# A change to a kernel

A Trainium2 kernel in raw Bass. Each change is traced through the code before it is run; then its result is given, and at the end why.

## The inputs

From the reference program:

~~~python
kernel_name = 'mk_prb_d1_jaxref_r8_88ab10'
_drawn_inputs = setup_inputs
def setup_inputs(seed: int=0):
    np.random.seed(seed)
    _w = jnp.asarray
    def _L0_attn_setup():
        import jax, jax.numpy as jnp
        import numpy as np
        N_HEAD = 16
        D_MODEL = 256
        key = jax.random.key(seed)
        ks = jax.random.split(key, 9)
        B, T, C = (2, 256, D_MODEL)
        s = 1.0 / np.sqrt(C)
        return {'idx': jax.random.normal(ks[0], (B, T, C), dtype=jnp.float32), 'Wq': jax.random.normal(ks[1], (C, C), dtype=jnp.float32) * s, 'bq': jnp.zeros((C,), dtype=jnp.float32), 'Wk': jax.random.normal(ks[2], (C, C), dtype=jnp.float32) * s, 'bk': jnp.zeros((C,), dtype=jnp.float32), 'Wv': jax.random.normal(ks[3], (C, C), dtype=jnp.float32) * s, 'bv': jnp.zeros((C,), dtype=jnp.float32), 'Wo': jax.random.normal(ks[4], (C, C), dtype=jnp.float32) * s, 'bo': jnp.zeros((C,), dtype=jnp.float32)}
    _L0_attn_in = _L0_attn_setup()
    def _L0_ffn_setup():
        import jax, jax.numpy as jnp
        import numpy as np
        NUM_EXPERTS = 8
        TOP_K = 2
        HIDDEN = 256
        INTER = 256
        SWIGLU_LIMIT = 7.0
        BATCH, SEQ = (4, 256)
        key = jax.random.key(seed)
        k0, k1, k2, k3, k4 = jax.random.split(key, 5)
        x = jax.random.normal(k0, (BATCH, SEQ, HIDDEN), jnp.float32)
        Wr = jax.random.normal(k1, (HIDDEN, NUM_EXPERTS), jnp.float32) * 0.02
        Wg = jax.random.normal(k2, (NUM_EXPERTS, HIDDEN, INTER), jnp.float32) * 0.02
        Wu = jax.random.normal(k3, (NUM_EXPERTS, HIDDEN, INTER), jnp.float32) * 0.02
        Wd = jax.random.normal(k4, (NUM_EXPERTS, INTER, HIDDEN), jnp.float32) * 0.02
        return {'hidden_states': x, 'Wr': Wr, 'Wg': Wg, 'Wu': Wu, 'Wd': Wd}
    _L0_ffn_in = _L0_ffn_setup()
    _d = {'L0_attn_idx': _L0_attn_in['idx'], 'L0_attn_Wq': _L0_attn_in['Wq'], 'L0_attn_bq': _L0_attn_in['bq'], 'L0_attn_Wk': _L0_attn_in['Wk'], 'L0_attn_bk': _L0_attn_in['bk'], 'L0_attn_Wv': _L0_attn_in['Wv'], 'L0_attn_bv': _L0_attn_in['bv'], 'L0_attn_Wo': _L0_attn_in['Wo'], 'L0_attn_bo': _L0_attn_in['bo'], 'L0_ffn_Wr': _L0_ffn_in['Wr'], 'L0_ffn_Wg': _L0_ffn_in['Wg'], 'L0_ffn_Wu': _L0_ffn_in['Wu'], 'L0_ffn_Wd': _L0_ffn_in['Wd']}
    _x0 = _d['L0_attn_idx']
    _d['L0_attn_idx'] = jax.random.normal(jax.random.fold_in(jax.random.key(seed), 1), (4, 1024, 256), dtype=_x0.dtype)
    del _x0
    return _d
def setup_inputs(seed=0):
    import zlib
    import numpy as np
    out = dict(_drawn_inputs(seed))
    spreads = {'L0_attn_bq': (0.0, 0.72),
     'L0_attn_bk': (0.0, 0.8),
     'L0_attn_bv': (0.0, 0.1),
     'L0_attn_bo': (0.0, 0.1)}
    factors = {'L0_ffn_Wr': 5.54, 'L0_ffn_Wg': 4.828, 'L0_ffn_Wu': 4.769, 'L0_ffn_Wd': 4.777}
    for name, (base, spread) in spreads.items():
        noise = np.random.default_rng([zlib.crc32(name.encode()), seed]).standard_normal(out[name].shape)
        drawn = base * np.exp(spread * noise) if base else spread * noise
        out[name] = jnp.asarray(drawn.astype(out[name].dtype))
    for name, factor in factors.items():
        out[name] = (out[name] * factor).astype(out[name].dtype)
    return out
~~~

## The kernel

This version passes the check below. Parts that the changes do not touch are left out, as marked.

~~~python
from contextlib import ExitStack
import numpy as np
import concourse.bass as bass
from concourse import mybir
F32 = mybir.dt.float32
F32R = mybir.dt.float32r
BF16 = mybir.dt.bfloat16
U32 = mybir.dt.uint32
ACT = mybir.ActivationFunctionType
ALU = mybir.AluOpType
AX = mybir.AxisListType
P = 128
B, T, C = 4, 1024, 256
H, D = 16, 16
E, I = 8, 256
# ... lines 16 to 18 left out
KC = C // P
TILES = B * T // P
SUP = 4
SW = SUP * P
NSUP = TILES // SUP
HG = 4
NG = H // HG
GROUPS = B * NG
GC = HG * D
QT = T // P
SCALE = 1.0 / D ** 0.5
VW = 32
Q_PARTS = [0, 0, 0, 1, 1, 2]
K_PARTS = [0, 1, 2, 0, 1, 0]
# ... lines 33 to 41 stand in the diff
    engine.wait_ge(semaphore, value)
def wait_alone(engine, semaphore, value, passed):
    if isinstance(value, int) and value <= 0:
        return
    engine.wait_ge(semaphore, value)
    engine.sem_inc(passed, 1)
def semaphores(nc, stack, names):
    return [stack.enter_context(nc.semaphore(n)) for n in names.split()]
def setup_phase(nc, m, a):
    with ExitStack() as stack:
        w_raw = stack.enter_context(nc.sbuf_tensor("w_raw", [P, KC, 4 * C + E], F32))
        loaded, built, hi_ready, lo_ready = semaphores(
# ... lines 54 to 63 stand in the diff
            for n, v in enumerate((a["bv"], a["bo"])):
                sp.dma_start(m["row_bias"][:, n, :], v.rearrange("(o c) -> o c", o=1).broadcast_to([P, C])).then_inc(loaded, 16)
        @block.scalar
        def _(act):
# ... lines 68 to 74 left out
            nc.vector.tensor_tensor(m["w_lo"][:], w_raw[:], m["w_hi"][:].bitcast(F32), ALU.subtract).then_inc(lo_ready, 1)
        @block.gpsimd
        def _(pool):
# ... lines 78 to 84 left out
            nc.gpsimd.affine_select(out=m["mask_b"][:], in_=m["mask_b"][:], compare_op=ALU.is_ge, fill=MASKED,
                                    base=0, pattern=[[-1, P]], channel_multiplier=1)
# ... lines 87 to 89 left out
            for par in range(2):
                nc.gpsimd.memset(m["v_ext"][:, par, :, :, D:D + 1], 1.0).then_inc(built, 1)
def project_phase(nc, m, x, xn_dram, parts_dram, slots_dram):
# ... lines 93 to 99 stand in the diff
        std, rstd = sb("std", [P, 2, SUP]), sb("rstd", [P, 2, SUP])
        ps_xt, ps_qk, ps_v = ps("ps_xt", [P, KC, SW]), ps("ps_qk", [P, 2, KC, SW]), ps("ps_v", [P, 2, 512])
        (stats_ready, mv_ready, std_ready, rstd_ready, xn_ready, xt_in_psum, hi_ready, lo_ready, qk_in_psum,
# ... lines 103 to 111 stand in the diff
        x_view = x.rearrange("b (n j p) c -> p (b n) j c", p=P, j=SUP)
        xn_view = xn_dram.rearrange("(n j p) c -> p n j c", p=P, j=SUP)
        parts_view = parts_dram.rearrange("r a b (k p) (h t) -> r a k h p b t", p=P, t=SW)
        units = [(q, k) for q in range(2) for k in range(KC)]
        PARTS_STORED = 16 * 3 * len(units)
        def rounds(engine, body):
            body(0, False)
            with engine.Fori(1, NSUP // 2 - 1) as it:
                body(it, False)
# ... lines 121 to 134 stand in the diff
                            sp.dma_start(parts_view[r, q, k, par][:, bass.ds(it, 1)],
                                         part[:, par, r, q, k].rearrange("p (o t) -> p o t", o=1)).then_inc(stored[par], 16)
# ... lines 137 to 144 left out
        def _(act):
            def hi(n, par):
# ... lines 147 to 152 stand in the diff
                    if not last:
                        root(n + 2, par)
                    if not (last and par):
                        hi(n + 1, 1 - par)
                    for u, (q, k) in enumerate(units):
                        act.wait_ge(qk_in_psum, 4 * n + u + 1)
# ... lines 159 to 164 stand in the diff
            rounds(act, body)
        @block.vector
        def _(dve):
# ... lines 168 to 217 left out
                normalise(n, n, 0)
            lo(0, 0)
# ... lines 220 to 242 stand in the diff
            def transposes(n, par):
                pe.wait_ge(xn_ready, n + 1)
                wait(pe, lo_ready, n)
# ... lines 246 to 274 left out
        sb = lambda name, shape, dt=F32: stack.enter_context(nc.sbuf_tensor(name, shape, dt))
        ps = lambda name, shape: stack.enter_context(nc.psum_tensor(name, shape, F32))
        cell = [P, TILES, E]
        order, left, first, second, t0 = (sb(n, cell) for n in ("order", "left", "first", "second", "t0"))
# ... lines 279 to 282 left out
        number, owner = sb("number", [P, MOE_TILES, E]), sb("owners", [P, MOE_TILES])
# ... lines 284 to 358 left out
                link(nc.vector.tensor_copy(m["slot"][:, n], total[:]))
            link(tt(number[:], per_expert(start[:, 3], MOE_TILES), number[:], ALU.is_le))
            link(nc.vector.tensor_reduce(owner[:], number[:, :, 1:], AX.X, ALU.add))
            link(nc.vector.tensor_copy(m["owner"][:], owner[:]))
STEPS = [(half, i) for half in range(2) for i in range(4 * (half + 1))]
DIAGONAL = [s for s, (half, i) in enumerate(STEPS) if i >= 4 * half]
LAG = 2
# ... lines 366 to 372 stand in the diff
BEFORE_ROWS = RING.index(("rows", 0, 0))
ROWS_PLACE = 14
RING_PLACE = {r: "end" for r in RING}
# ... lines 376 to 382 stand in the diff
        sb = lambda name, shape, dt=F32: stack.enter_context(nc.sbuf_tensor(name, shape, dt))
        ps = lambda name, shape: stack.enter_context(nc.psum_tensor(name, shape, F32))
        prob, heads_out = sb("prob", [P, P_SETS, HG, SW]), sb("heads_out", [P, 2, SW])
        neg_max, max_part = sb("neg_max", [P, 2, HG, QT]), sb("max_part", [HG * QT, 2, 3, P], BF16)
# ... lines 387 to 397 stand in the diff
        rows_view = xn_dram.rearrange("(n j p) c -> p n j c", p=P, j=2)
        block = stack.enter_context(nc.Block())
        q_stack, k_stack, v_ext, attn = m["q_stack"], m["k_stack"], m["v_ext"], m["attn"]
# ... lines 401 to 409 left out
        def group_pairs(it, g):
            return NG // 2 * it + g // 2
# ... lines 412 to 426 left out
        def _(sp):
# ... lines 428 to 431 left out
            def max_rows(k2, g):
                sp.wait_ge(split_ready, k2)
                for r in range(3):
                    sp.dma_start(q_stack[PR + r:PR + r + 1, g % STACKS].rearrange("o h (j t) -> o (h j) t", t=P),
# ... lines 436 to 442 stand in the diff
            max_rows(1, 0)
            def body(n, it, g, last):
                if not (last and g + 2 >= NG):
                    sp.wait_ge(scores_done, len(STEPS) * HG * n + 1)
                    load(n + 2, g, (g + 2) % STACKS)
                if not (last and g + 1 >= NG):
                    load_rows(n + 1, it, g + 1)
                    max_rows(n + 2, g + 1)
            rounds(sp, body)
        @block.gpsimd
        def _(pool):
            def values(n, g):
                nc.gpsimd.tensor_copy(v_ext[:, g % 2, :, :, :D],
                                      m["v_all"][:, n].rearrange("p k (h d) -> p k h d", h=HG)).then_inc(v_ready, 1)
            values(0, 0)
# ... lines 458 to 470 stand in the diff
                    block_ = prob[:, s % P_SETS, :, :P]
                    nc.gpsimd.affine_select(out=block_, in_=block_, compare_op=ALU.is_ge, fill=0.0, base=0,
                                            pattern=[[0, HG], [1, P]], channel_multiplier=-1).then_inc(masked, 1)
                    if d == 1 and not (last and g + 1 >= NG):
                        pool.wait_ge(values_done, P_SETS + NS * n)
                        values(n + 1, g + 1)
                    if d == 2:
                        scatter(n, it, g)
                wait_alone(pool, scattered[g % 2], 64 * (group_pairs(it, g) + 1), m["passed"])
                pool.sem_inc(rows_free, 1)
            rounds(pool, body)
        @block.scalar
        def _(act):
# ... lines 484 to 489 left out
            def body(n, it, g, last):
                for s in range(NS):
                    for h in range(HG):
                        _, w = width(s)
                        U = HG * (NS * n + s) + h
                        act.wait_ge(scores_done, U + 1)
                        if h == 0:
                            act.wait_ge(values_done, NS * n + s + 1)
                        nc.scalar.activation(prob[:, s % P_SETS, h, :w], ps_s[:, score_bank(s, h), :w], ACT.Exp,
                                             scale=SCALE).then_inc(exp_done, 1)
                        if (s, h) == (6, 0):
                            copy_out(n, g, 0, len(FIRST_RING) + len(RING) * n)
                copy_out(n, g, 1, len(FIRST_RING) + len(RING) * n)
# ... lines 503 to 509 stand in the diff
                gg = g + ahead
                if kind == "max":
                    j, h, heads = MAX_UNITS[u]
# ... lines 513 to 543 left out
            def body(n, it, g, last):
                for r, at, slot in ring_units(it, g, last):
                    ring(r, n, it, g, at, slot)
            rounds(dve, body)
        @block.tensor
        def _(pe):
            def ring(unit, n, it, g, at, slot):
# ... lines 551 to 570 left out
                for hh in range(heads):
# ... lines 572 to 580 left out
                    last = nc.tensor.matmul(ps_ring[:, slot, at_:at_ + P], m["ident_b"][:], m["mask_b"][:],
                                            start=False, stop=True)
# ... lines 583 to 589 stand in the diff
                first, w = width(s)
                U = HG * (NS * n + s) + h
                if s == 0 and h == 0:
                    pe.wait_ge(max_loaded[g % 2], 48 * (group_pairs(it, g) + 1))
# ... lines 594 to 611 left out
            def body(n, it, g, last):
                places = {}
                for r, at, slot in ring_units(it, g, last):
                    places.setdefault(RING_PLACE[r], []).append((r, at, slot))
                def ring_behind(place):
                    for r, at, slot in places.get(place, []):
                        ring(r, n, it, g, at, slot)
                for s in range(NS + LAG):
                    if s < NS:
                        for h in range(HG):
                            scores(n, it, g, s, h)
# ... lines 623 to 628 stand in the diff
    with ExitStack() as stack:
        sb = lambda name, shape, dt=F32: stack.enter_context(nc.sbuf_tensor(name, shape, dt))
# ... lines 631 to 637 stand in the diff
        (w_hi_ready, w_lo_ready, x_turned, x_hi, x_lo, gu_done, gate_ready, clip_ready, inner_ready, h_turned,
         h_hi, h_lo, y_done, y_copied) = semaphores(
            nc, stack, "we_hi_ready we_lo_ready x_turned x_hi x_lo gu_done gate_ready clip_ready inner_ready "
# ... lines 641 to 656 stand in the diff
            for r in range(MOE_UNROLL):
                k = MOE_UNROLL * it + r
                ok = (lambda back, k=k: valid(k - back) if isinstance(k, int) else True)
                yield k, r, ok
        @block.sync
        def _(sp):
            for e in range(E):
                wait(sp, w_lo_ready, e - 1)
                for w, at in ((a["Wg"], 0), (a["Wu"], I), (a["Wd"], 2 * I)):
                    sp.dma_start(w_raw[:, e % 2, :, at:at + I], w[e].rearrange("(c p) i -> p c i", p=P)).then_inc(w_loaded[e % 2], 16)
# ... lines 667 to 681 stand in the diff
                act.wait_ge(w_loaded[e % 2], 48 * (e // 2 + 1))
                nc.scalar.activation(w_hi[:, e], w_raw[:, e % 2], ACT.Copy).then_inc(w_hi_ready, 1)
            def body(it, valid):
                for k, r, ok in tiles(it, valid):
# ... lines 686 to 696 left out
                    if ok(HT):
                        j, q = k - HT, (r - HT) % 2
                        act.wait_ge(h_turned, j + 1)
                        wait(act, y_done, j - 1)
                        nc.scalar.activation(ht_hi[:, q], ps_ht[:, q, :C].rearrange("p (c t) -> p c t", c=KC),
                                             ACT.Copy).then_inc(h_hi, 1)
# ... lines 703 to 709 stand in the diff
        def _(pool):
            def body(it, valid):
# ... lines 712 to 721 stand in the diff
                dve.wait_ge(w_hi_ready, e + 1)
                nc.vector.tensor_tensor(w_lo[:, e], w_raw[:, e % 2], w_hi[:, e].bitcast(F32), ALU.subtract).then_inc(w_lo_ready, 1)
            def body(it, valid):
                for k, r, ok in tiles(it, valid):
                    if ok(TURN):
                        j, q = k - TURN, (r - TURN) % 2
                        dve.wait_ge(x_hi, j + 1)
                        nc.vector.tensor_tensor(xt_lo[:, q], ps_xt[:, q, :C].rearrange("p (c t) -> p c t", c=KC),
                                                xt_hi[:, q].bitcast(F32), ALU.subtract).then_inc(x_lo, 1)
                    if ok(HT):
                        j, q = k - HT, (r - HT) % 2
                        dve.wait_ge(h_hi, j + 1)
                        nc.vector.tensor_tensor(ht_lo[:, q], ps_ht[:, q, :C].rearrange("p (c t) -> p c t", c=KC),
                                                ht_hi[:, q].bitcast(F32), ALU.subtract).then_inc(h_lo, 1)
                    if ok(GU):
                        j, q = k - GU, (r - GU) % 2
                        dve.wait_ge(clip_ready, j + 1)
                        wait(dve, h_turned, j - 1)
                        nc.vector.tensor_tensor(inner[:, q], ps_gu[:, q, I:], clipped[:, q], ALU.mult).then_inc(inner_ready, 1)
            rounds(dve, body)
        @block.tensor
# ... lines 743 to 748 stand in the diff
                        pe.wait_ge(x_loaded[rj], 16 * (it + 1 - (r < TURN)))
                        wait(pe, x_lo, j - 1)
                        for c in range(KC):
                            last = nc.tensor.transpose(ps_xt[:, q, c * P:(c + 1) * P], x_in[:, rj, c * P:(c + 1) * P], m["ident"][:])
# ... lines 753 to 759 stand in the diff
                        for i, (w, v, c) in enumerate(terms):
                            last = nc.tensor.matmul(ps_gu[:, q], v[:, q, c], w[:, e, c, :2 * I], start=(i == 0), stop=(i == len(terms) - 1))
                        last.then_inc(gu_done, 1)
                    if ok(HT):
                        j, q = k - HT, (r - HT) % 2
                        pe.wait_ge(inner_ready, j + 1)
                        wait(pe, h_lo, j - 1)
                        for c in range(KC):
                            last = nc.tensor.transpose(ps_ht[:, q, c * P:(c + 1) * P], inner[:, q, c * P:(c + 1) * P], m["ident"][:])
# ... lines 769 to 775 stand in the diff
                        for i, (w, v, c) in enumerate(terms):
# ... lines 777 to 779 left out
def output_phase(nc, m, x, y_dram, out):
# ... lines 781 to 894 stand in the diff
            "qk_bias": ([P, 2, KC], F32), "row_bias": ([P, 2, C], F32), "eps": ([P, 1], F32),
# ... lines 896 to 912 stand in the diff
        output_phase(nc, m, a["x"], y_dram, out)
# ... lines 914 to 928 left out
~~~

## The check

Each version is built for the chip and then run in the instruction-level simulator with its race detector on. The run must end, and the outputs must be finite and agree with the reference within bounds. A version can fail by a data race, a semaphore race, a deadlock, NaN or inf, wrong values, a read of memory that it has not written, or a refusal by the build. The simulator fills memory that was never written with NaN and refuses most reads of bytes that still belong to an earlier tile. The race detector takes semaphore waits and drains, with what follows from them, as order. Queue order serves between TensorE's matmuls and transposes, except in the row-tile case below; on another engine it does not order a compute instruction's write after an earlier compute instruction's read, whatever the distance. It also counts as data races, when nothing orders them, two engines on one PSUM bank and 32-partition quadrant, reads included; two matmuls from different row tiles of one tiling mode into one bank and quadrant; and two Pool instructions in which different Q7 cores both read or both write the same 16 partitions, the cores being counted from each operand's start partition. A wait on an engine's compute instruction covers its earlier compute instructions. Most reads of SBUF or PSUM bytes last written under another tensor's name are refused, padding included.

## Change 1, to the kernel above

~~~diff
--- before.py
+++ after.py
@@ -33,9 +33,10 @@
 PR = D * len(Q_PARTS)
 SR = PR + 3
 STACKS = NG
-MOE_UNROLL = 4
+MOE_UNROLL = 8
 MOE_TILES = -(-((2 * B * T + E * (P - 1)) // P) // MOE_UNROLL) * MOE_UNROLL
-ZERO_TILES = 8
+ZERO_TILES = MOE_TILES // NSUP
+ROW = C + 1
 def wait(engine, semaphore, value):
     if isinstance(value, int) and value <= 0:
         return
@@ -54,10 +55,14 @@
             nc, stack, "weights_loaded constants_built weights_hi weights_lo")
         block = stack.enter_context(nc.Block())
         rows = lambda w: w.rearrange("(k p) c -> p k c", p=P)
+        x_all = m["attn"][:].rearrange("p g t c -> p (g t c)").rearrange("p (n j c) -> p n j c", n=NSUP, j=SUP)
+        x_view = a["x"].rearrange("b (n j p) c -> p (b n) j c", p=P, j=SUP)
         @block.sync
         def _(sp):
             for w, at in ((a["Wq"], 0), (a["Wk"], C), (a["Wv"], 2 * C), (a["Wr"], 3 * C), (a["Wo"], 3 * C + E)):
                 sp.dma_start(w_raw[:, :, at:at + w.shape[1]], rows(w)).then_inc(loaded, 16)
+            for n in range(2):
+                sp.dma_start(x_all[:, n], x_view[:, n]).then_inc(m["x_loaded"][n], 16)
             for n, v in enumerate((a["bq"], a["bk"])):
                 sp.dma_start(m["qk_bias"][:, n, :], v.rearrange("(k p) -> p k", p=P),
                              allow_slow_non_contiguous=True).then_inc(loaded, 16)
@@ -93,7 +98,8 @@
     with ExitStack() as stack:
         sb = lambda name, shape, dt=F32: stack.enter_context(nc.sbuf_tensor(name, shape, dt))
         ps = lambda name, shape: stack.enter_context(nc.psum_tensor(name, shape, F32))
-        x_all, xn = sb("x_all", [P, NSUP, SUP, C]), sb("xn", [P, 2, SUP, C])
+        x_all = m["attn"][:].rearrange("p g t c -> p (g t c)").rearrange("p (n j c) -> p n j c", n=NSUP, j=SUP)
+        xn = sb("xn", [P, 2, SUP, C])
         xt_hi, xt_lo = sb("xt_hi", [P, 2, KC, SW], F32R), sb("xt_lo", [P, 2, KC, SW], F32R)
         part, rest = sb("part", [P, 2, 3, 2, KC, SW], BF16), sb("rest", [P, 2, 2, KC, SW])
         stats, mv = sb("stats", [P, SUP, 6]), sb("mv", [P, 2, SUP, 2])
@@ -103,9 +109,9 @@
          part0_ready, rest_ready, part1_ready, part2_ready, v_in_psum, v_ready) = semaphores(
             nc, stack, "stats_ready mv_ready std_ready rstd_ready xn_ready xt_in_psum hi_ready lo_ready qk_in_psum "
             "part0_ready rest_ready part1_ready part2_ready v_in_psum v_ready")
-        zeros = sb("zeros", [P, ZERO_TILES * C])
+        zeros = sb("zeros", [P, ZERO_TILES, ROW])
         zeros_ready, zeroed = semaphores(nc, stack, "zeros_ready zeroed")
-        x_loaded = semaphores(nc, stack, "x_loaded_even x_loaded_odd")
+        x_loaded = m["x_loaded"]
         xn_stored = semaphores(nc, stack, "xn_stored_even xn_stored_odd")
         stored = semaphores(nc, stack, "parts_stored_even parts_stored_odd")
         block = stack.enter_context(nc.Block())
@@ -121,14 +127,12 @@
             body(NSUP // 2 - 1, True)
         @block.sync
         def _(sp):
-            for n in range(NSUP):
+            for n in range(2, NSUP):
                 wait(sp, x_loaded[n % 2], 16 * (n // 2))
                 sp.dma_start(x_all[:, n], x_view[:, n]).then_inc(x_loaded[n % 2], 16)
             def body(it, last):
                 for par in range(2):
                     n = 2 * it + par
-                    wait(sp, xn_ready, n + 1)
-                    sp.dma_start(xn_view[:, bass.ds(n, 1)], xn[:, par:par + 1]).then_inc(xn_stored[par], 16)
                     wait(sp, part2_ready, 4 * (n + 1))
                     for r in range(3):
                         for q, k in units:
@@ -147,6 +151,7 @@
                 act.wait_ge(xt_in_psum, n + 1)
                 wait(act, v_in_psum, SUP * (n - 1))
                 nc.scalar.activation(xt_hi[:, par], ps_xt[:], ACT.Copy).then_inc(hi_ready, 1)
+                act.dma_start(xn_view[:, bass.ds(n, 1)], xn[:, par:par + 1]).then_inc(xn_stored[par], 16)
             def body(it, last):
                 for par in range(2):
                     n = 2 * it + par
@@ -159,6 +164,13 @@
                         wait(act, stored[par], PARTS_STORED * it)
                         nc.scalar.activation(part[:, par, 0, q, k], ps_qk[:, q, k], ACT.Identity,
                                              bias=m["qk_bias"][:, q, k:k + 1]).then_inc(part0_ready, 1)
+                        if u:
+                            second_part(n, par, u - 1)
+                    second_part(n, par, len(units) - 1)
+            def second_part(n, par, u):
+                q, k = units[u]
+                act.wait_ge(rest_ready, 4 * n + u + 1)
+                nc.scalar.activation(part[:, par, 1, q, k], rest[:, par, q, k], ACT.Copy).then_inc(part1_ready, 1)
             root(0, 0)
             root(1, 1)
             hi(0, 0)
@@ -220,23 +232,27 @@
             rounds(dve, body)
         @block.gpsimd
         def _(pool):
+            nc.gpsimd.memset(m["k_stack"][PR:P], 1.0).then_inc(zeros_ready, 1)
+            pool.wait_ge(zeros_ready, 1)
             nc.gpsimd.memset(zeros[:], 0.0).then_inc(zeros_ready, 1)
-            pool.wait_ge(zeros_ready, 1)
-            with pool.Fori(0, MOE_TILES // ZERO_TILES) as i:
-                pool.dma_start(slots_dram.rearrange("(i p j) c -> p i (j c)", p=P, j=ZERO_TILES)[:, bass.ds(i, 1)],
-                               zeros[:].rearrange("p (o w) -> p o w", o=1)).then_inc(zeroed, 16)
+            nc.gpsimd.iota(m["token_row"][:], [[2 * P, TILES], [1, 2]], base=0, channel_multiplier=2)
+            pool.wait_ge(zeros_ready, 2)
+            nc.gpsimd.iota(zeros[:, :, C:].bitcast(U32), [[0, ZERO_TILES], [0, 1]], base=2 * B * T,
+                           channel_multiplier=1).then_inc(zeros_ready, 1)
+            pool.wait_ge(zeros_ready, 3)
             def body(it, last):
                 for par in range(2):
                     n = 2 * it + par
+                    wait_alone(pool, xn_ready, n + 1, m["passed"])
+                    pool.dma_start(slots_dram.rearrange("(i j p) c -> p i j c", p=P, j=ZERO_TILES)[:, bass.ds(n, 1)],
+                                   zeros[:].rearrange("p (o j) c -> p o j c", o=1)).then_inc(zeroed, 16)
                     wait(pool, stored[par], PARTS_STORED * it)
                     for u, (q, k) in enumerate(units):
-                        wait_alone(pool, rest_ready, 4 * n + u + 1, m["passed"])
-                        nc.gpsimd.tensor_copy(part[:, par, 1, q, k], rest[:, par, q, k]).then_inc(part1_ready, 1)
-                        pool.wait_ge(part1_ready, 4 * n + u + 1)
+                        wait_alone(pool, part1_ready, 4 * n + u + 1, m["passed"])
                         nc.gpsimd.tensor_tensor(part[:, par, 2, q, k], rest[:, par, q, k], part[:, par, 1, q, k],
                                                 ALU.subtract).then_inc(part2_ready, 1)
             rounds(pool, body)
-            pool.wait_ge(zeroed, 16 * (MOE_TILES // ZERO_TILES))
+            pool.wait_ge(zeroed, 16 * NSUP)
         @block.tensor
         def _(pe):
             passes = lambda par: ((m["w_hi"], xt_hi), (m["w_hi"], xt_lo), (m["w_lo"], xt_hi))
@@ -366,7 +382,7 @@
 P_SETS = 3
 S_BANKS = 3
 MAX_UNITS = [(j, h, n) for j in range(QT) for n in (4 if j < 2 else 2 if j < 4 else 1,) for h in range(0, HG, n)]
-AHEAD = 3
+AHEAD = 4
 RING = ([("max", 1, u) for u in range(AHEAD, 14)] + [("rows", 0, 0)]
         + [("max", 1, u) for u in range(14, len(MAX_UNITS))] + [("turn", 1, 0)]
         + [("max", 2, u) for u in range(AHEAD)] + [("rows", 0, 1)])
@@ -376,7 +392,7 @@
 for v, r in enumerate(RING[:RING.index(("turn", 1, 0))]):
     v += ROWS_PLACE - BEFORE_ROWS if v >= BEFORE_ROWS else 0
     RING_PLACE[r] = (v // 2, 2 * (v % 2) + 1)
-RING_PLACE["turn", 1, 0] = (len(STEPS) - 1, HG - 1)
+RING_PLACE["turn", 1, 0] = (len(STEPS), "sums")
 FIRST_RING = [("max", 0, u) for u in range(len(MAX_UNITS))] + [("turn", 0, 0)] + [("max", 1, u) for u in range(AHEAD)]
 def attention_phase(nc, m, parts_dram, xn_dram, slots_dram):
     with ExitStack() as stack:
@@ -387,11 +403,11 @@
         max_rest, recip = sb("max_rest", [HG * QT, 2, P]), sb("recip", [P, 2, 4, HG])
         ps_ring, ps_s, ps_o = ps("ps_ring", [P, 2, 1024]), ps("ps_s", [P, S_BANKS, SW]), ps("ps_o", [P, SW])
         (scores_done, exp_done, masked, values_done, ring_done, ring_free, split, split_ready, copied, recip_ready,
-         v_ready, ones_ready) = semaphores(nc, stack, "scores_done exp_done masked values_done ring_done ring_free "
-                               "split split_ready heads_copied recip_ready v_ext_ready ones_ready")
+         v_ready) = semaphores(nc, stack, "scores_done exp_done masked values_done ring_done ring_free "
+                               "split split_ready heads_copied recip_ready v_ext_ready")
         loaded = semaphores(nc, stack, "stack_loaded_even stack_loaded_odd")
         max_loaded = semaphores(nc, stack, "max_loaded_even max_loaded_odd")
-        rows, row_slot = sb("rows", [P, 2, 2, C]), sb("row_slot", [P, 2, 2, 2], U32)
+        rows, row_slot = sb("rows", [P, 2, 2, 2, ROW]), sb("row_slot", [P, 2, 2, 2], U32)
         rows_loaded = semaphores(nc, stack, "rows_loaded_even rows_loaded_odd")
         scattered = semaphores(nc, stack, "scattered_even scattered_odd")
         slot_copied, rows_free = semaphores(nc, stack, "slot_copied rows_free")
@@ -436,7 +452,8 @@
                                  max_part[:, g % 2, r]).then_inc(max_loaded[g % 2], 16)
             def load_rows(n, it, g):
                 wait_alone(sp, rows_free, n + 1, m["passed"])
-                sp.dma_start(rows[:, g % 2:g % 2 + 1], rows_view[:, bass.ds(n, 1)]).then_inc(rows_loaded[g % 2], 16)
+                for which in range(2):
+                    sp.dma_start(rows[:, g % 2:g % 2 + 1, :, which, :C], rows_view[:, bass.ds(n, 1)]).then_inc(rows_loaded[g % 2], 16)
             for n in range(2):
                 load(n, n, n)
             load_rows(0, 0, 0)
@@ -458,13 +475,15 @@
             pool.sem_inc(rows_free, 2)
             def scatter(n, it, g):
                 nc.gpsimd.tensor_copy(row_slot[:, g % 2], m["slot"][:, :, bass.ds(2 * n, 2)]).then_inc(slot_copied, 1)
-                pool.wait_ge(slot_copied, n + 1)
-                wait_alone(pool, rows_loaded[g % 2], 16 * (group_pairs(it, g) + 1), m["passed"])
+                nc.gpsimd.tensor_copy(rows[:, g % 2, :, :, C:].bitcast(U32).rearrange("p j w o -> p j (w o)"),
+                                      m["token_row"][:, bass.ds(2 * n, 2), :]).then_inc(slot_copied, 1)
+                pool.wait_ge(slot_copied, 2 * n + 2)
+                wait_alone(pool, rows_loaded[g % 2], 32 * (group_pairs(it, g) + 1), m["passed"])
                 for j in range(2):
                     for which in range(2):
                         nc.gpsimd.indirect_dma_start(
                             slots_dram, bass.IndirectOffsetOnAxis(ap=row_slot[:, g % 2, which, j:j + 1], axis=0),
-                            rows[:, g % 2, j], None).then_inc(scattered[g % 2], 16)
+                            rows[:, g % 2, j, which], None).then_inc(scattered[g % 2], 16)
             def body(n, it, g, last):
                 for d, s in enumerate(DIAGONAL):
                     wait_alone(pool, exp_done, S_BANKS + HG * (NS * n + s + 1), m["passed"])
@@ -503,7 +522,6 @@
             rounds(act, body)
         @block.vector
         def _(dve):
-            nc.vector.memset(k_stack[PR:P], 1.0).then_inc(ones_ready, 1)
             def ring(unit, n, it, g, at, slot):
                 kind, ahead, u = unit
                 dve.wait_ge(ring_done, at + 1)
@@ -583,7 +601,6 @@
                 last.then_inc(ring_done, 1)
             for v, r in enumerate(FIRST_RING):
                 ring(r, 0, 0, 0, v, v % 2)
-            pe.wait_ge(ones_ready, 1)
             pe.sem_inc(values_done, P_SETS)
             def scores(n, it, g, s, h):
                 half, i = STEPS[s]
@@ -623,6 +640,7 @@
                             ring_behind((s, h))
                     if s >= LAG:
                         sums(n, g, s - LAG)
+                        ring_behind((s, "sums"))
                 ring_behind("end")
             rounds(pe, body)
 def expert_phase(nc, m, a, slots_dram, y_dram):
@@ -631,7 +649,7 @@
         ps = lambda name, shape: stack.enter_context(nc.psum_tensor(name, shape, F32))
         W = 2 * I + C
         w_hi, w_lo, w_raw = sb("we_hi", [P, E, KC, W], F32R), sb("we_lo", [P, E, KC, W], F32R), sb("we_raw", [P, 2, KC, W])
-        x_in, y_out = sb("slot_in", [P, MOE_UNROLL, C]), sb("slot_out", [P, MOE_UNROLL, C])
+        x_in, y_out = sb("slot_in", [P, MOE_UNROLL, ROW]), sb("slot_out", [P, MOE_UNROLL, C])
         xt_hi, xt_lo, ht_hi, ht_lo = (sb(n, [P, 2, KC, P], F32R) for n in ("sx_hi", "sx_lo", "sh_hi", "sh_lo"))
         gate, clipped, inner = (sb(n, [P, 2, I]) for n in ("gate", "clipped", "inner"))
         ps_xt, ps_gu, ps_ht, ps_y = (ps(n, [P, 2, 512]) for n in ("ps_sx", "ps_gu", "ps_sh", "ps_y"))
@@ -641,16 +659,14 @@
             "h_turned h_hi h_lo y_done y_copied")
         w_loaded = semaphores(nc, stack, "we_loaded_even we_loaded_odd")
         x_loaded = semaphores(nc, stack, " ".join(f"slot_loaded_{r}" for r in range(MOE_UNROLL)))
-        y_stored = semaphores(nc, stack, " ".join(f"slot_stored_{r}" for r in range(MOE_UNROLL)))
+        y_sent = semaphores(nc, stack, " ".join(f"slot_sent_{r}" for r in range(MOE_UNROLL)))
         block = stack.enter_context(nc.Block())
         x_view = slots_dram.rearrange("(k p) c -> p k c", p=P)
-        y_view = y_dram.rearrange("(k p) c -> p k c", p=P)
         ROUNDS = MOE_TILES // MOE_UNROLL
         TURN, GU, HT, DOWN = 1, 2, 3, 4
         def rounds(engine, body):
             body(0, lambda k: 0 <= k)
-            body(1, lambda k: 0 <= k)
-            with engine.Fori(2, ROUNDS) as it:
+            with engine.Fori(1, ROUNDS) as it:
                 body(it, lambda k: True)
             body(ROUNDS, lambda k: k < MOE_TILES)
         def tiles(it, valid):
@@ -667,15 +683,9 @@
             def body(it, valid):
                 for k, r, ok in tiles(it, valid):
                     if ok(0):
-                        wait(sp, x_turned, k - 3)
+                        wait(sp, y_sent[r], 16 * it)
                         sp.dma_start(x_in[:, r:r + 1], x_view[:, bass.ds(k, 1)]).then_inc(x_loaded[r], 16)
-                    if ok(DOWN):
-                        j, rj = k - DOWN, (r - DOWN) % MOE_UNROLL
-                        wait(sp, y_copied, j + 1)
-                        sp.dma_start(y_view[:, bass.ds(j, 1)], y_out[:, rj:rj + 1]).then_inc(y_stored[rj], 16)
             rounds(sp, body)
-            for r in range(MOE_UNROLL):
-                sp.wait_ge(y_stored[r], 16 * ROUNDS)
         @block.scalar
         def _(act):
             for e in range(E):
@@ -703,7 +713,7 @@
                     if ok(DOWN):
                         j, q, rj = k - DOWN, (r - DOWN) % 2, (r - DOWN) % MOE_UNROLL
                         act.wait_ge(y_done, j + 1)
-                        wait(act, y_stored[rj], 16 * (it - 1))
+                        wait(act, y_sent[rj], 16 * (it - (r < DOWN)))
                         nc.scalar.activation(y_out[:, rj], ps_y[:, q, :C], ACT.Copy).then_inc(y_copied, 1)
             rounds(act, body)
         @block.gpsimd
@@ -712,10 +722,18 @@
                 for k, r, ok in tiles(it, valid):
                     if ok(GU):
                         j, q = k - GU, (r - GU) % 2
-                        pool.wait_ge(gate_ready, j + 1)
+                        wait_alone(pool, gate_ready, j + 1, m["passed"])
                         wait_alone(pool, inner_ready, j - 1, m["passed"])
                         nc.gpsimd.tensor_scalar(clipped[:, q], gate[:, q], LIMIT, -LIMIT, ALU.min, ALU.max).then_inc(clip_ready, 1)
+                    if ok(DOWN + 1):
+                        j, rj = k - DOWN - 1, (r - DOWN - 1) % MOE_UNROLL
+                        wait_alone(pool, y_copied, j + 1, m["passed"])
+                        nc.gpsimd.indirect_dma_start(
+                            y_dram, bass.IndirectOffsetOnAxis(ap=x_in[:, rj, C:].bitcast(U32), axis=0),
+                            y_out[:, rj], None).then_inc(y_sent[rj], 16)
             rounds(pool, body)
+            for r in range(MOE_UNROLL):
+                pool.wait_ge(y_sent[r], 16 * ROUNDS)
         @block.vector
         def _(dve):
             for e in range(E):
@@ -743,6 +761,12 @@
         def _(pe):
             pe.wait_ge(w_lo_ready, E)
             def body(it, valid):
+                first = max(MOE_UNROLL * it - DOWN, 0) if isinstance(it, int) else MOE_UNROLL * it - DOWN
+                count = min(MOE_UNROLL * it + MOE_UNROLL - GU, MOE_TILES) - first if isinstance(it, int) else MOE_UNROLL + DOWN - GU
+                _, experts = nc.values_load_multi_w_load_instructions(
+                    m["owner"][0:1, bass.ds(first, count)], engines=[mybir.EngineType.PE], min_val=0, max_val=E - 1,
+                    skip_runtime_bounds_check_because="it counts seven comparisons")
+                back = 0 if isinstance(it, int) and it == 0 else DOWN
                 for k, r, ok in tiles(it, valid):
                     if ok(TURN):
                         j, q, rj = k - TURN, (r - TURN) % 2, (r - TURN) % MOE_UNROLL
@@ -753,7 +777,7 @@
                         last.then_inc(x_turned, 1)
                     if ok(GU):
                         j, q = k - GU, (r - GU) % 2
-                        e = pe.value_load(m["owner"][0:1, bass.ds(j, 1)], min_val=0, max_val=E - 1)
+                        e = experts[r - GU + back]
                         pe.wait_ge(x_lo, j + 1)
                         wait(pe, inner_ready, j - 1)
                         terms = [(w, v, c) for c in range(KC) for w, v in ((w_hi, xt_hi), (w_hi, xt_lo), (w_lo, xt_hi))]
@@ -769,7 +793,7 @@
                         last.then_inc(h_turned, 1)
                     if ok(DOWN):
                         j, q = k - DOWN, (r - DOWN) % 2
-                        e = pe.value_load(m["owner"][0:1, bass.ds(j, 1)], min_val=0, max_val=E - 1)
+                        e = experts[r - DOWN + back]
                         pe.wait_ge(h_lo, j + 1)
                         wait(pe, y_copied, j - 1)
                         terms = [(w, v, c) for c in range(KC) for w, v in ((w_hi, ht_hi), (w_hi, ht_lo), (w_lo, ht_hi))]
@@ -781,114 +805,123 @@
     with ExitStack() as stack:
         sb = lambda name, shape, dt=F32: stack.enter_context(nc.sbuf_tensor(name, shape, dt))
         ps = lambda name, shape: stack.enter_context(nc.psum_tensor(name, shape, F32))
-        x_in, heads, both, biased, one_in, result = (sb(n, [P, 2, C]) for n in (
-            "res_in", "heads", "both", "biased", "one_in", "result"))
-        expert_y = sb("expert_y", [P, 2, 2, C])
+        RU = 4
+        x_in, biased, heads, both, first, two, result = (sb(n, [P, RU, C]) for n in (
+            "res_in", "biased", "heads", "both", "first_y", "two", "result"))
+        y_in = sb("y_in", [P, RU, 2, C])
         a_hi, a_lo = (sb(n, [P, 2, KC, P], F32R) for n in ("a_hi", "a_lo"))
-        y_slot = sb("y_slot", [P, 2, 2, 1], U32)
         ps_at, ps_z = (ps(n, [P, 2, 512]) for n in ("ps_at", "ps_z"))
-        (heads_ready, turned, hi_ready, lo_ready, projected, biased_ready, both_ready, one_ready, result_ready,
-         slot_ready) = semaphores(nc, stack, "heads_ready heads_turned a_hi_ready a_lo_ready projected biased_ready "
-                                  "both_ready one_ready result_ready slot_ready")
-        x_loaded = semaphores(nc, stack, "res_loaded_even res_loaded_odd")
-        gathered = semaphores(nc, stack, "gathered_even gathered_odd")
-        stored = semaphores(nc, stack, "out_stored_even out_stored_odd")
+        (heads_ready, turned, hi_ready, lo_ready, projected, biased_ready, both_ready, first_ready, two_ready,
+         result_ready) = semaphores(nc, stack, "heads_ready heads_turned a_hi_ready a_lo_ready projected biased_ready "
+                                    "both_ready first_ready two_ready result_ready")
+        loaded = semaphores(nc, stack, " ".join(f"tile_loaded_{r}" for r in range(RU)))
+        stored = semaphores(nc, stack, " ".join(f"out_stored_{r}" for r in range(RU)))
         block = stack.enter_context(nc.Block())
         x_view = x.rearrange("b (j p) c -> p (b j) c", p=P)
+        y_view = y_dram[:2 * B * T].rearrange("(t p w) c -> p t w c", p=P, w=2)
         out_view = out.rearrange("b (j p) c -> p (b j) c", p=P)
         WO = 3 * C + E
+        LOADED = 32
         def rounds(engine, body):
             body(0)
-            with engine.Fori(1, TILES // 2) as it:
+            with engine.Fori(1, TILES // RU) as it:
                 body(it)
+        def tiles(it):
+            for r in range(RU):
+                yield RU * it + r, r
         @block.sync
         def _(sp):
             def body(it):
-                for r in range(2):
-                    t = 2 * it + r
-                    wait(sp, biased_ready, t - 1)
-                    sp.dma_start(x_in[:, r:r + 1], x_view[:, bass.ds(t, 1)]).then_inc(x_loaded[r], 16)
-                    if not isinstance(t, int) or t:
-                        store(t - 1, 1 - r)
-            def store(t, r):
-                sp.wait_ge(result_ready, t + 1)
-                sp.dma_start(out_view[:, bass.ds(t, 1)], result[:, r:r + 1]).then_inc(stored[r], 16)
+                for t, r in tiles(it):
+                    wait(sp, result_ready, t - RU + 1)
+                    sp.dma_start(x_in[:, r:r + 1], x_view[:, bass.ds(t, 1)]).then_inc(loaded[r], 16)
+                    sp.dma_start(y_in[:, r:r + 1], y_view[:, bass.ds(t, 1)]).then_inc(loaded[r], 16)
             rounds(sp, body)
-            store(TILES - 1, 1)
-            for r in range(2):
-                sp.wait_ge(stored[r], 16 * TILES // 2)
         @block.gpsimd
         def _(pool):
+            def finish(t, r, it):
+                wait_alone(pool, two_ready, t + 1, m["passed"])
+                pool.wait_ge(first_ready, t + 1)
+                wait(pool, stored[r], 16 * it)
+                nc.gpsimd.tensor_tensor(result[:, r], two[:, r], first[:, r], ALU.add).then_inc(result_ready, 1)
+                pool.wait_ge(result_ready, t + 1)
+                pool.dma_start(out_view[:, bass.ds(t, 1)], result[:, r:r + 1]).then_inc(stored[r], 16)
             def body(it):
-                for r in range(2):
-                    t = 2 * it + r
-                    wait(pool, result_ready, t - 1)
-                    nc.gpsimd.tensor_copy(y_slot[:, r], m["slot"][:, :, bass.ds(t, 1)]).then_inc(slot_ready, 1)
-                    wait_alone(pool, slot_ready, t + 1, m["passed"])
-                    for which in range(2):
-                        nc.gpsimd.indirect_dma_start(
-                            expert_y[:, r, which], None, y_dram,
-                            bass.IndirectOffsetOnAxis(ap=y_slot[:, r, which], axis=0)).then_inc(gathered[r], 16)
+                for t, r in tiles(it):
+                    wait_alone(pool, loaded[r], LOADED * (it + 1), m["passed"])
+                    wait(pool, both_ready, t - RU + 1)
+                    nc.gpsimd.tensor_tensor(biased[:, r], x_in[:, r], m["row_bias"][:, 1], ALU.add).then_inc(biased_ready, 1)
+                    if r or not isinstance(it, int):
+                        finish(t - 1, (r - 1) % RU, it if r else it - 1)
             rounds(pool, body)
+            finish(TILES - 1, RU - 1, TILES // RU - 1)
+            for r in range(RU):
+                pool.wait_ge(stored[r], 16 * TILES // RU)
         @block.scalar
         def _(act):
             def body(it):
-                for r in range(2):
-                    t = 2 * it + r
-                    wait(act, turned, t - 1)
-                    nc.scalar.activation(heads[:, r].rearrange("p (g c) -> p g c", g=NG),
-                                         m["attn"][:, :, t], ACT.Copy).then_inc(heads_ready, 1)
+                for t, r in tiles(it):
+                    wait(act, turned, t - RU + 1)
+                    nc.scalar.activation(heads[:, r].rearrange("p (g c) -> p g c", g=NG), m["attn"][:, :, t],
+                                         ACT.Copy).then_inc(heads_ready, 1)
+                    act.wait_ge(loaded[r], LOADED * (it + 1))
+                    wait(act, result_ready, t - RU + 1)
+                    nc.scalar.activation(first[:, r], y_in[:, r, 0], ACT.Copy,
+                                         scale=m["weight"][:, 0, bass.ds(t, 1)]).then_inc(first_ready, 1)
                     act.wait_ge(turned, t + 1)
                     wait(act, projected, t - 1)
-                    nc.scalar.activation(a_hi[:, r], ps_at[:, r, :C].rearrange("p (c t) -> p c t", c=KC), ACT.Copy).then_inc(hi_ready, 1)
+                    nc.scalar.activation(a_hi[:, r % 2], ps_at[:, r % 2, :C].rearrange("p (c t) -> p c t", c=KC),
+                                         ACT.Copy).then_inc(hi_ready, 1)
             rounds(act, body)
         @block.vector
         def _(dve):
+            def low(t, r):
+                dve.wait_ge(hi_ready, t + 1)
+                nc.vector.tensor_tensor(a_lo[:, r % 2], ps_at[:, r % 2, :C].rearrange("p (c t) -> p c t", c=KC),
+                                        a_hi[:, r % 2].bitcast(F32), ALU.subtract).then_inc(lo_ready, 1)
+            def add(t, r, it):
+                dve.wait_ge(projected, t + 1)
+                dve.wait_ge(biased_ready, t + 1)
+                nc.vector.tensor_tensor(both[:, r], ps_z[:, r % 2, :C], biased[:, r], ALU.add).then_inc(both_ready, 1)
+                dve.wait_ge(both_ready, t + 1)
+                dve.wait_ge(loaded[r], LOADED * (it + 1))
+                wait(dve, result_ready, t - RU + 1)
+                nc.vector.scalar_tensor_tensor(out=two[:, r], in0=y_in[:, r, 1], scalar=m["weight"][:, 1, bass.ds(t, 1)],
+                                               in1=both[:, r], op0=ALU.mult, op1=ALU.add).then_inc(two_ready, 1)
             def body(it):
-                for r in range(2):
-                    t = 2 * it + r
-                    dve.wait_ge(hi_ready, t + 1)
-                    nc.vector.tensor_tensor(a_lo[:, r], ps_at[:, r, :C].rearrange("p (c t) -> p c t", c=KC),
-                                            a_hi[:, r].bitcast(F32), ALU.subtract).then_inc(lo_ready, 1)
-                    dve.wait_ge(x_loaded[r], 16 * (it + 1))
-                    wait(dve, both_ready, t - 1)
-                    nc.vector.tensor_tensor(biased[:, r], x_in[:, r], m["row_bias"][:, 1], ALU.add).then_inc(biased_ready, 1)
-                    dve.wait_ge(biased_ready, t + 1)
-                    dve.wait_ge(projected, t + 1)
-                    wait(dve, one_ready, t - 1)
-                    nc.vector.tensor_tensor(both[:, r], ps_z[:, r, :C], biased[:, r], ALU.add).then_inc(both_ready, 1)
-                    dve.wait_ge(both_ready, t + 1)
-                    dve.wait_ge(gathered[r], 32 * (it + 1))
-                    wait(dve, result_ready, t - 1)
-                    nc.vector.scalar_tensor_tensor(out=one_in[:, r], in0=expert_y[:, r, 0], scalar=m["weight"][:, 0, bass.ds(t, 1)],
-                                                   in1=both[:, r], op0=ALU.mult, op1=ALU.add).then_inc(one_ready, 1)
-                    dve.wait_ge(one_ready, t + 1)
-                    wait(dve, stored[r], 16 * it)
-                    nc.vector.scalar_tensor_tensor(out=result[:, r], in0=expert_y[:, r, 1], scalar=m["weight"][:, 1, bass.ds(t, 1)],
-                                                   in1=one_in[:, r], op0=ALU.mult, op1=ALU.add).then_inc(result_ready, 1)
+                for t, r in tiles(it):
+                    low(t, r)
+                    if r or not isinstance(it, int):
+                        add(t - 1, (r - 1) % RU, it if r else it - 1)
             rounds(dve, body)
+            add(TILES - 1, RU - 1, TILES // RU - 1)
         @block.tensor
         def _(pe):
+            terms = [(w, v, c) for c in range(KC) for w, v in ((m["w_hi"], a_hi), (m["w_hi"], a_lo), (m["w_lo"], a_hi))]
+            def turn(t, r):
+                pe.wait_ge(heads_ready, t + 1)
+                wait(pe, lo_ready, t - 1)
+                for c in range(KC):
+                    last = nc.tensor.transpose(ps_at[:, r % 2, c * P:(c + 1) * P], heads[:, r, c * P:(c + 1) * P], m["ident"][:])
+                last.then_inc(turned, 1)
+            def project(t, r):
+                pe.wait_ge(lo_ready, t + 1)
+                wait(pe, both_ready, t - 1)
+                for i, (w, v, c) in enumerate(terms):
+                    last = nc.tensor.matmul(ps_z[:, r % 2, :C], v[:, r % 2, c], w[:, c, WO:WO + C], start=(i == 0), stop=(i == len(terms) - 1))
+                last.then_inc(projected, 1)
             def body(it):
-                for r in range(2):
-                    t = 2 * it + r
-                    pe.wait_ge(heads_ready, t + 1)
-                    wait(pe, lo_ready, t - 1)
-                    for c in range(KC):
-                        last = nc.tensor.transpose(ps_at[:, r, c * P:(c + 1) * P], heads[:, r, c * P:(c + 1) * P], m["ident"][:])
-                    last.then_inc(turned, 1)
-                    pe.wait_ge(lo_ready, t + 1)
-                    wait(pe, both_ready, t - 1)
-                    terms = [(w, v, c) for c in range(KC) for w, v in ((m["w_hi"], a_hi), (m["w_hi"], a_lo), (m["w_lo"], a_hi))]
-                    for i, (w, v, c) in enumerate(terms):
-                        last = nc.tensor.matmul(ps_z[:, r, :C], v[:, r, c], w[:, c, WO:WO + C], start=(i == 0), stop=(i == len(terms) - 1))
-                    last.then_inc(projected, 1)
+                for t, r in tiles(it):
+                    turn(t, r)
+                    if r or not isinstance(it, int):
+                        project(t - 1, (r - 1) % RU)
             rounds(pe, body)
+            project(TILES - 1, RU - 1)
 def program(nc, a, out):
     xn_dram = nc.dram_tensor("xn_scratch", (B * T, C), F32, kind="Internal").ap()
     parts_dram = nc.dram_tensor("parts_scratch", (3, 2, B, C, T), BF16, kind="Internal").ap()
-    slots_dram = nc.dram_tensor("slots_scratch", (MOE_TILES * P, C), F32, kind="Internal").ap()
-    y_dram = nc.dram_tensor("y_scratch", (MOE_TILES * P, C), F32, kind="Internal").ap()
+    slots_dram = nc.dram_tensor("slots_scratch", (MOE_TILES * P, ROW), F32, kind="Internal").ap()
+    y_dram = nc.dram_tensor("y_scratch", (2 * B * T + P, C), F32, kind="Internal").ap()
     with ExitStack() as stack:
         shapes = {
             "w_hi": ([P, KC, 4 * C + E], F32R), "w_lo": ([P, KC, 4 * C + E], F32R),
@@ -896,17 +929,20 @@
             "ident": ([P, P], F32), "ident_b": ([P, P], BF16), "mask_b": ([P, P], BF16),
             "attn": ([P, NG, TILES, GC], F32), "logits": ([P, TILES, E], F32),
             "weight": ([P, 2, TILES], F32), "slot": ([P, 2, TILES], U32), "owner": ([P, MOE_TILES], U32),
+            "token_row": ([P, TILES, 2], U32),
         }
         m = {n: stack.enter_context(nc.sbuf_tensor(n, sh, dt)) for n, (sh, dt) in shapes.items()}
+        m["x_loaded"] = semaphores(nc, stack, "x_loaded_even x_loaded_odd")
         m["passed"] = stack.enter_context(nc.semaphore("passed"))
         with ExitStack() as stack2:
-            more = {"v_all": ([P, GROUPS, QT, GC], F32), "v_ext": ([P, 2, QT, HG, VW], F32)}
+            more = {"v_all": ([P, GROUPS, QT, GC], F32), "v_ext": ([P, 2, QT, HG, VW], F32),
+                    "k_stack": ([P, STACKS, HG, T], BF16)}
             m.update({n: stack2.enter_context(nc.sbuf_tensor(n, sh, dt)) for n, (sh, dt) in more.items()})
             setup_phase(nc, m, a)
             project_phase(nc, m, a["x"], xn_dram, parts_dram, slots_dram)
             route_phase(nc, m)
             with ExitStack() as stack3:
-                more = {"q_stack": ([P, STACKS, HG, T], BF16), "k_stack": ([P, STACKS, HG, T], BF16)}
+                more = {"q_stack": ([P, STACKS, HG, T], BF16)}
                 m.update({n: stack3.enter_context(nc.sbuf_tensor(n, sh, dt)) for n, (sh, dt) in more.items()})
                 attention_phase(nc, m, parts_dram, xn_dram, slots_dram)
         expert_phase(nc, m, a, slots_dram, y_dram)
~~~

### Trace

1. Hunks in order.
- Constants: `MOE_UNROLL` 8, `MOE_TILES` = 72, `ZERO_TILES` = 72//8 = 9, `ROW` = 257.
- Setup and project: `x_all` becomes a view of `m["attn"]`; loads 0 and 1 move to setup on the shared `x_loaded`.
- `zeros` is [P,9,257]; the xn store moves from SP to ACT inside `hi`.
- `second_part` moves from Pool to ACT (`rest_ready`, `part1_ready`).
- Pool in project: `k_stack` memset, two iotas, zero DMAs per n, `zeroed`.
- `AHEAD` 4; "turn" is placed at `(12,"sums")`; `ones_ready` is removed.
- `rows` is [P,2,2,2,257]; `rows_loaded` counts 32, `slot_copied` counts 2 per n.
- Expert: `x_in` is 257 wide; `y_sent` replaces `y_stored`; Pool scatters y; experts are loaded in bulk.
- Output phase is rewritten with RU = 4.
- `program`: new DRAM shapes, `token_row`, `k_stack` moved to `stack2`.

2. x loads. `attn` holds 4·32·64 = 8192 floats per partition; the view needs 8·4·256 = 8192. The loads keep the name `attn`. For n=2, SP waits `x_loaded[0]`≥16; for n=7, `x_loaded[1]`≥48. One DMA is in flight per semaphore. The readers' waits are left out.

3. xn store on ACT. It follows `act.wait_ge(xt_in_psum, n + 1)`. The PE waited `xn_ready` ≥ n+1 before those transposes, so xn[par] is written. `hi` runs for n=0..7, four stores per parity as before. The DVE's wait on `xn_stored` is left out; the counts it sees are unchanged.

4. `second_part`. ACT waits `rest_ready` ≥ 4n+u after issuing part0 of unit u. Can rest(u-1) need something later from ACT? It needs part0(u-1), already issued; the DVE lines are left out. Is the write of `part[:,par,1]` after the store of round it-1? ACT waited `stored[par]` ≥ 192·it before part0. Pool waits `part1_ready` ≥ 4n+u+1, which also covers `rest_ready` through ACT's wait. Reuse of `rest[par]` at n+2: DVE follows part0(n+2), which follows `stored`, which follows `part2_ready` ≥ 4(n+1). Both readers are finished.

5. Pool preamble. `memset(k_stack[PR:P])` covers partitions 96–127; the operand starts at 96, so counting from there it is cores 0–1. `wait_ge(zeros_ready, 1)` separates it from the `zeros` memset. The `token_row` iota has no increment and writes another tensor. The wait at 2 orders the second iota after the memset of `zeros`; the wait at 3 covers both iotas. Could the core rule pair the `k_stack` memset with a later Pool write? The wait at 1 precedes all of them. Values: `token_row` = 256t + w + 2p, maximum 7936+1+254 = 8191. Pad index is 8192+p ≤ 8319 < 8320 rows.

6. Zero DMAs: eight of 9 tiles give 72 tiles, `zeroed` reaches 128 and is waited once at 128. Runs are 257 floats, 8·9 descriptors per engine. The wait `xn_ready` ≥ n+1 depends on nothing from Pool in round n.

7. Space. Project peak in KiB: persistent w_hi, w_lo 16.1, attn 32, small ≈6; v_all 16·8·64·4 = 32; v_ext 8; k_stack 4·4·1024·2 = 32; xn 8, xt 16, part 24, rest 16, zeros 9.0. Total ≈ 200, against ≈ 199 before (x_all 32 out, k_stack 32 in, zeros +1). The Trainium skill page "SBUF — State Buffer" puts the usable size near 208. Expert phase: 54 + 96 + 12 + 16 + 8 + 6 ≈ 192. Both fit.

8. Attention scatter. Pool writes `row_slot` and `rows[..., C:]` in group n. The scatters of n-2 were awaited by Pool (`scattered[g%2]` ≥ 64·(pairs+1)) at the end of that body. `slot_copied` ≥ 2n+2 covers both copies. SP loads write columns 0..255 and Pool column 256: disjoint bytes. Two loads give 32 per group; for n=0 the wait is 32, for n=15 (it=3, g=3, pairs 7) it is 256 = 8 groups × 32. The next same-parity loads wait `rows_free`, so the count cannot be filled early.

9. Ring order. RING has 10+1+8+1+4+1 = 25 units, as before (11+1+8+1+3+1). `MAX_UNITS` = 2+4+16 = 22. Rows sits at v=14, place (7,1); max units after it at v 15..22, last place (11,1). Turn now at s=12 after `sums(10)`, inside `range(14)`; the "end" units follow. PE order equals RING order. The PE `ring` waits and `copy_out` are left out. The ones in `k_stack` are written two phases earlier, under the same name.

10. Expert loads. ROUNDS = 9. Tile k into `x_in[r]` waits `y_sent[r]` ≥ 16·it, the scatter of tile k-8. That scatter followed `y_copied`, hence the transposes reading `x_in`, and it is itself the reader of the index column. Deadlock? The scatter of j needs only tiles ≤ j+3 on PE, less than j+8. The scatter waits `y_copied`, which descends from the PE's `x_loaded` wait, so the index is landed.

11. ACT write of `y_out[rj]`, j = k-4: for r<4, j is in round it-1 and needs 16·(it-1); for r≥4, 16·it. The expression gives both; at it=1, r=0 it is a wait for 0. Last round: Pool scatters k-5 for k=72..76, tiles 67..71; each `y_sent` ends at 144.

12. Expert indices. it=0: first 0, count 6, GU index r-2 = j for 0..5, DOWN r-4. Loop: first 8it-4, count 10; GU index r+2 ≤ 9 gives j = 8it+r-2; DOWN index r. it=8 reads 60..69. it=9: first 68, count 4; GU r=0,1 gives indices 2,3; DOWN 0..3. In range. Ten registers at once: the Trainium skill does not say how many PE has.

13. Scatter destinations. Within one DMA, real rows carry unique tokens and pad rows 8192+p with distinct p. Across DMAs, pad slots of different tiles name the same row 8192+p. About 1024 slots are pads, with whole unused tiles at the end likely (8192 rows plus per-expert padding in 9216). Do scatters j and j+1 have an order? Pool waits only `y_copied` between them; `y_sent[rj]` orders j against j+8 only. The Trainium skill page "DMA: Bandwidth & Descriptors" states that DMAs through one queue are not ordered without a wait on completion. Two neighbouring tiles with pad at the same p write the same DRAM row unordered. Also every scatter names all of `y_dram` as destination; the passing attention scatters are likewise in flight together, so only real row overlap can matter, and here it exists.

14. Output. SP reload of slot r waits `result_ready` ≥ t-3, covering Pool, ACT and DVE readers of tile t-4. `loaded[r]` ≥ 32(it+1) counts both DMAs. `both[r]` reuse: DVE's earlier read of t-4 is ordered by its wait `result_ready` ≥ (t-1)-3+... = t-4 in add(t-1), which covers tile t-5 only; but `biased_ready` ≥ t+1 follows Pool's `loaded[r]`, which follows `result_ready` ≥ t-3. Closed. `a_lo` reuse follows `hi_ready`, after `projected` ≥ t-1. `ps_at` bank r%2: turn(t) waits `lo_ready` ≥ t-1; ACT then DVE read in order. PE turn(t+1) precedes project(t) with no cycle. `y_view` row 256t+2p+w matches `token_row`.

15. Weighing. Counts, indices and values close. The fault left is step 13: unordered scatters writing shared pad rows 8192+p of `y_dram`, on every schedule. Register limits and hidden ring waits are lesser risks. The forecast is a data race.

Verdict before the run: it fails with a data race (chance of passing: 42 in 100).

### Result

The version failed with a data race.

~~~text
RaceCondition: Single-core race (core 0)
WRITE(y_scratch) without proper synchronization with prior op WRITE(y_scratch) that updates slot_sent_2 to 144, but this WRITE only waited on slot_sent_2 >= 128. Both are SDMA packets (numbered per (queue, engine) ring, over the whole run, in the order their producers registered them): prior is packet #138 on SWDGE queue 0 (qPoolDynamic) engine 0; current is packet #139 on SWDGE queue 0 (qPoolDynamic) engine 0: same ring (engine 0), but no packet from #138 up to (not including) #139 carries DMB or WB, and a bit on the later packet itself orders nothing before it. Remedy: DMB or WB on the earli [cut]
Prior Instruction I-8821 :  PL DMACopy out=[dt.float32@y_scratch_set:[[256, 8320], [1, 256]]] in=[dt.float32@slot_out_set+512:[[2048, 128], [1, 256]], dt.uint32@slot_in_set+770:[[2056, 128], [1, 1]], R[Pool_last_index_8819]] queue=qPoolDynamic mode=Copy oob_is_err=True cce_op=AluOpType.bypass single_packet=False ant_dge_precooked=False  update:S[slot_sent_2]+=16
Current Instruction I-8833 :  PL DMACopy out=[dt.float32@y_scratch_set:[[256, 8320], [1, 256]]] in=[dt.float32@slot_out_set+768:[[2048, 128], [1, 256]], dt.uint32@slot_in_set+1027:[[2056, 128], [1, 1]], R[Pool_last_index_8831]] queue=qPoolDynamic mode=Copy oob_is_err=True cce_op=AluOpType.bypass single_packet=False ant_dge_precooked=False  update:S[slot_sent_3]+=16
~~~

## Trying a fix

Step 13 found this fault. `slot_sent_2` at 144 marks the scatter of tile 66 and `slot_sent_3` belongs to tile 67; the current write is ordered only behind 128, tile 58. The message is cut in its remedy. Pad rows must differ wherever scatters overlap.

~~~diff
--- before.py
+++ after.py
@@ -238,5 +238,5 @@
             nc.gpsimd.iota(m["token_row"][:], [[2 * P, TILES], [1, 2]], base=0, channel_multiplier=2)
             pool.wait_ge(zeros_ready, 2)
-            nc.gpsimd.iota(zeros[:, :, C:].bitcast(U32), [[0, ZERO_TILES], [0, 1]], base=2 * B * T,
+            nc.gpsimd.iota(zeros[:, :, C:].bitcast(U32), [[P, ZERO_TILES], [0, 1]], base=2 * B * T,
                            channel_multiplier=1).then_inc(zeros_ready, 1)
             pool.wait_ge(zeros_ready, 3)
@@ -922,5 +922,5 @@
     parts_dram = nc.dram_tensor("parts_scratch", (3, 2, B, C, T), BF16, kind="Internal").ap()
     slots_dram = nc.dram_tensor("slots_scratch", (MOE_TILES * P, ROW), F32, kind="Internal").ap()
-    y_dram = nc.dram_tensor("y_scratch", (2 * B * T + P, C), F32, kind="Internal").ap()
+    y_dram = nc.dram_tensor("y_scratch", (2 * B * T + ZERO_TILES * P, C), F32, kind="Internal").ap()
     with ExitStack() as stack:
         shapes = {
~~~

Pad slot p of tile k now names row 8192 + 128·(k mod 9) + p, at most 9343 of 9344 rows. Tiles sharing pad rows lie at least nine apart, and the ACT wait on `y_sent` before `y_copied` orders scatter j-8 before scatter j. Real rows stay below 8192, and `y_view` reads only those. SBUF totals do not move. The output phase, not yet reached, is the main remaining risk; its counts close on recounting. Chance of passing: 83 in 100.

The patched version passed the check.

The patched version passed, which bears out the cause for these inputs in the simulator; it was not run on a chip. The patch cures the overlap with distinct rows and adds no wait. It gives up no part of the change, at a cost of 1024 more rows in `y_scratch`. The printed code shows no other place that needs the same repair.

## Why change 1 failed

Step 13 names the rule: a shared queue does not order two DMAs' writes, so overlapping ones need a completion wait. Before the change each tile was stored to its own `y_view` rows.

The printed code reads only `y_dram[:2 * B * T]`, so the raced rows reach no output; the check objects to the unordered writes all the same.

The trace in hindsight. Step 13 decided it, by the right cause. Two of its phrases are false. "`y_sent[rj]` orders j against j+8 only": the load of j+8 gates PE's TURN at k = j+9, ahead of GU for j+7, whose `gate_ready` Pool awaits before scatter j+4, so scatters from j+4 onward follow j (the lines that raise `gate_ready` are left out) and j+1 to j+3 stay unordered; for j ≥ 64 there is no tile j+8, and no later scatter follows j. "Pool waits only `y_copied` between them": it also waits `gate_ready` and `inner_ready`, neither covering scatter j.

Step 10's "needs only tiles ≤ j+3 on PE" is one short: Pool awaits the gate of j+3 before scatter j, and on PE GU for j+3 comes after TURN for j+4; j+4 is still less than j+8, so its conclusion stands.

Steps 2, 3, 4 and 9 rested on left-out waits, and step 12 left PE's register count open. The patched version keeps those lines, which settles them for the build and the simulator alone. The trace named no second fault, and the run of the patched version showed none.

To carry over. When per-tile stores become indirect scatters with several DMAs in flight, check that the destination indices, those of dummies and pads included, are distinct across all tiles with no completion wait between them, not just within one DMA.
